# A change to a kernel

A Trainium2 kernel in raw Bass. Each change is traced through the code before it is run; then its result is given, and at the end why.

## The inputs

From the reference program:

~~~python
kernel_name = 'mk_xattn_ffn_d4_seqx_r4_e9e46a'
~~~

The reference program's inputs, by name, type and shape:

~~~text
x: float32 [16, 112, 256]
ctx_1024: float32 [16, 375, 256]
mask_BxS_ik0: int32 [16, 112]
mask_1xSxS2_ff0: float32 [1, 112, 375]
L0_xattn_wq: float32 [256, 256]
L0_xattn_wk: float32 [256, 256]
L0_xattn_wv: float32 [256, 256]
L0_xattn_wo: float32 [256, 256]
L0_xattn_bq: float32 [256]
L0_xattn_bk: float32 [256]
L0_xattn_bv: float32 [256]
L0_xattn_bo: float32 [256]
L0_ffn_Wg: float32 [256, 8]
L0_ffn_W1: float32 [8, 256, 1024]
L0_ffn_b1: float32 [8, 1024]
L0_ffn_W2: float32 [8, 1024, 256]
L0_ffn_b2: float32 [8, 256]
L1_xattn_kernel_q: float32 [1, 1, 256, 256]
L1_xattn_kernel_k: float32 [1, 1, 256, 256]
L1_xattn_kernel_v: float32 [1, 1, 256, 256]
L1_xattn_bias_q: float32 [256]
L1_xattn_bias_k: float32 [256]
L1_xattn_bias_v: float32 [256]
L1_ffn_ln1_g: float32 [256]
L1_ffn_ln1_b: float32 [256]
L1_ffn_Wqkv: float32 [256, 768]
L1_ffn_Wproj: float32 [256, 256]
L1_ffn_ln2_g: float32 [256]
L1_ffn_ln2_b: float32 [256]
L1_ffn_Wgate: float32 [256, 8]
L1_ffn_W1: float32 [8, 256, 1024]
L1_ffn_b1: float32 [8, 1024]
L1_ffn_W2: float32 [8, 1024, 256]
L1_ffn_b2: float32 [8, 256]
L2_xattn_Wq: float32 [256, 1024]
L2_xattn_Wk: float32 [256, 1024]
L2_xattn_Wv: float32 [256, 1024]
L2_xattn_Wo: float32 [1024, 256]
L2_ffn_w_gate: float32 [256, 8]
L2_ffn_b_gate: float32 [8]
L2_ffn_W1: float32 [8, 256, 1024]
L2_ffn_b1: float32 [8, 1024]
L2_ffn_W2: float32 [8, 1024, 256]
L2_ffn_b2: float32 [8, 256]
L3_xattn_W_Query: float32 [256, 1024]
L3_xattn_W_Key: float32 [256, 1024]
L3_xattn_W_Value: float32 [256, 1024]
L3_xattn_W_Output: float32 [1024, 256]
L3_xattn_B_Query: float32 [1024]
L3_xattn_B_Key: float32 [1024]
L3_xattn_B_Value: float32 [1024]
L3_xattn_B_Output: float32 [256]
L3_ffn_router_w: float32 [16, 256]
L3_ffn_router_bias: float32 [16]
L3_ffn_up_proj: float32 [16, 256, 128]
L3_ffn_gate_proj: float32 [16, 256, 128]
L3_ffn_down_proj: float32 [16, 128, 256]
L3_ffn_sh_gate: float32 [256, 256]
L3_ffn_sh_up: float32 [256, 256]
L3_ffn_sh_down: float32 [256, 256]
~~~

## The kernel

This version passes the check below. Parts that the changes do not touch are left out, as marked.

~~~python
from contextlib import ExitStack
import concourse.bass as bass
from concourse import mybir
# ... lines 4 to 9 stand in the diff
B, T, D = 16, 112, 256
S, SJ, J = 375, 125, 3
P = 128
DC = D // P
H = 16
HALF = 512
CREDIT = 64
NEG = -1e30
LAYERS = 99
class Counter:
    def __init__(self, sem, start):
        self.sem, self.start = sem, start
    def at(self, n):
        return n + self.start
    def stage_over(self, n):
        self.start += n
class Batch:
    def __init__(self, i, k):
        self.n = 2 * i + k
        self.half = i + k // 2
        self.par = k % 2
        self.i, self.k = i, k
    def __add__(self, d):
        return Batch(self.i, self.k + d)
def before(b, h, d):
    return (b, h - d) if h >= d else (b + -1, h - d + H)
class Core:
    def __init__(self, nc, ctx):
        self.nc, self.ctx, self.counters = nc, ctx, {}
        self.bank = [ctx.enter_context(nc.psum_tensor(f"bank{i}", [P, HALF], F32)) for i in range(8)]
    def keep(self, name, shape, dt=F32):
        return self.ctx.enter_context(self.nc.sbuf_tensor(name, shape, dt))
    def counter(self, name):
        if name not in self.counters:
            start = 0 if name in BY_POOL_DMA else CREDIT
            self.counters[name] = Counter(self.ctx.enter_context(self.nc.semaphore(name)), start)
        return self.counters[name]
def load_start(nc, core, x_in, ident_in):
    loaded = core.counter("start_loaded")
    with nc.Block() as block:
        @block.gpsimd
        def _(pool):
            for s in core.counters.values():
                if s.start:
                    pool.sem_inc(s.sem, s.start)
            pool.memset(core.neg_half[:, :], -0.5)
            pool.memset(core.ones[:, :], 1.0)
            pool.memset(core.h_all[:, :, :], 0.0).then_inc(core.filled_sem, 1)
        @block.sync
        def _(sp):
            sp.dma_start(core.ident[:, :], ident_in).then_inc(core.start_sem, 16)
            sp.dma_start(core.x[:, :, :], x_in.rearrange("b t d -> t b d")).then_inc(core.start_sem, 16)
            sp.wait_ge(core.filled_sem, 1)
            for r in range(core.slots_in.shape[0] // (B * T)):
# ... lines 64 to 69 stand in the diff
        @block.sync
        def _(sp):
            sp.dma_start(out.rearrange("b t d -> t b d"), core.x[:, :, :]).then_inc(stored.sem, 16)
            sp.wait_ge(stored.sem, stored.at(16))
def cross_attention(nc, core, name, ctx_in, w, dh, mask=None):
# ... lines 75 to 82 left out
    G = min(H, HALF // dh)
# ... lines 84 to 99 left out
    with ctx:
        def sb(n, shape, dt=F32):
            return ctx.enter_context(nc.sbuf_tensor(f"{name}_{n}", shape, dt))
# ... lines 103 to 111 left out
        probs = [sb(f"probs{i}", [T, S]) for i in range(2)]
        probsT = [sb(f"probsT{i}", [SJ, J, T]) for i in range(2)]
        negmax = [sb(f"negmax{i}", [T, H]) for i in range(2)]
# ... lines 115 to 121 left out
        if mask:
            steps = sb("steps", [T, B], I32)
            stepsf = sb("stepsf", [T, B])
            upto = sb("upto", [T, T])
# ... lines 126 to 133 stand in the diff
        rstd_ready = core.counter("rstd_ready")
        normed_ready = core.counter("normed_ready")
        scored = core.counter("scored")
        maxed = core.counter("maxed")
        exped = core.counter("exped")
# ... lines 139 to 141 left out
        o_ready = core.counter("o_ready")
        setup_done = core.counter("setup_done")
        cums = core.counter("cums")
        made = {c: core.counter(f"made_{c}") for c in "LQKVOY"}
        taken = {c: core.counter(f"taken_{c}") for c in "LQKVOY"}
        nweights = 4 + (4 if biased else 0) + (4 if mask else 0)
        psS, psT, psO, ring = core.bank[0:2], core.bank[2:4], core.bank[4:6], core.bank[6:8]
# ... lines 149 to 194 left out
        with nc.Block() as block:
            @block.sync
            def _(sp):
# ... lines 198 to 202 left out
                if mask:
                    sp.dma_start(steps[:, :], mask["steps"]).then_inc(weights.sem, 16)
                    sp.dma_start(upto[:, :], mask["upto"]).then_inc(weights.sem, 16)
                    sp.dma_start(keys[:, :], mask["keys"].partition_broadcast(T)).then_inc(weights.sem, 16)
                    sp.dma_start(headmask[:, :], mask["headmask"]).then_inc(weights.sem, 16)
# ... lines 208 to 212 left out
                with sp.Fori(0, (B - 2) // 2) as i:
                    for k in (2, 3):
                        b = Batch(i, k)
                        sp.wait_ge(made["V"].sem, made["V"].at(count("V%d" % (NV - 1), b + -2)))
                        load(b)
            @block.tensor
            def _(pe):
                def piece(p, b, slot):
                    at, prior = slot
                    if prior:
                        kind = prior[0]
                        pe.wait_ge(taken[kind[0]].sem, taken[kind[0]].at(count(kind, prior[1])))
# ... lines 225 to 228 left out
                    elif p[0] == "Q":
                        pe.wait_ge(taken["L"].sem, taken["L"].at(count("L1", b)))
# ... lines 231 to 247 left out
                    elif p[0] == "O":
                        pe.wait_ge(o_ready.sem, o_ready.at(NG * b.n + NG))
# ... lines 250 to 261 left out
                    ins.then_inc(made[p[0]].sem, 1)
                def scores(b, h):
# ... lines 264 to 266 left out
                    if EC > 2:
                        at = h * dh % P
                        pe.matmul(psS[h % 2][0:T, 0:S], q[b.par][at:at + dh, h * dh // P, :],
# ... lines 270 to 277 stand in the diff
                        ins = pe.transpose(psT[h % 2][0:SJ, j * T:(j + 1) * T],
                                           probs[h % 2][:, j * SJ:(j + 1) * SJ], core.ident[0:T, 0:T])
                    ins.then_inc(turned.sem, 1)
                def values(b, h):
                    pe.wait_ge(probsT_ready.sem, probsT_ready.at(H * b.n + h + 1))
                    if h == 0:
                        pe.wait_ge(taken["V"].sem, taken["V"].at(NV * b.n + NV))
                    if h % G == 0:
                        pe.wait_ge(o_ready.sem, o_ready.at(NG * b.n + h // G - 1))
# ... lines 287 to 291 left out
                def heads(b, b_first, b_last):
# ... lines 293 to 302 left out
                def first(b):
                    where = first_slots()
                    for p in first_pieces:
                        at, prior = where[p]
# ... lines 307 to 327 left out
            def _(act):
                act.preload_act_table(ACT.Exp)
                act.wait_ge(weights.sem, weights.at(16 * nweights))
                def take(p, b, at):
# ... lines 332 to 334 left out
                    act.wait_ge(made[p[0]].sem, made[p[0]].at(count(p, b)))
# ... lines 336 to 345 left out
                    else:
# ... lines 347 to 351 left out
                        else:
                            ins = act.activation(oT[:, cs[0]:cs[-1] + 1, :],
                                                 bank[:, 0:len(cs) * T].rearrange("p (c t) -> p c t", t=T), ACT.Copy)
                    ins.then_inc(taken[p[0]].sem, 1)
                def heads(b, b_first, b_last):
                    where = slots(b_first)
# ... lines 358 to 364 stand in the diff
                            take(p, b + d, where[p][0] if not b_last else tails.index(p) % 2)
# ... lines 366 to 375 left out
            def _(pool):
# ... lines 377 to 386 left out
            def _(dve):
                def x_of(b):
                    return core.x[:, bass.ds(b.n, 1), :].rearrange("t a d -> t (a d)")
                def normalise_start(b):
# ... lines 391 to 394 left out
                    dve.tensor_scalar(stats[:, 8:9], stats[:, 7:8], 1e-5, None, ALU.add).then_inc(var_ready.sem, 1)
                def normalise_end(b):
                    dve.wait_ge(rstd_ready.sem, rstd_ready.at(b.n + 1))
                    dve.tensor_scalar(normed[:, :], x_of(b), stats[:, 6:7], stats[:, 9:10], ALU.subtract, ALU.mult)\
# ... lines 399 to 406 stand in the diff
                        return
                    dve.wait_ge(made[p[0]].sem, made[p[0]].at(count(p, b)))
                    if p[0] == "Y":
# ... lines 410 to 422 left out
                    else:
                        HC = P // dh
                        for c in range(EC):
                            ins = dve.scalar_tensor_tensor(
                                out=q[b.par][:, c * HC:(c + 1) * HC, :],
                                in0=bank[:, c * T:(c + 1) * T].unsqueeze(1).broadcast_to([P, HC, T]),
                                scalar=bq[:, c:c + 1], in1=headmask[:, :].unsqueeze(2).broadcast_to([P, HC, T]),
                                op0=ALU.add, op1=ALU.mult)
# ... lines 431 to 444 stand in the diff
                                    psT[h % 2][0:SJ, 0:J * T].rearrange("p (j t) -> p j t", t=T))\
                        .then_inc(probsT_ready.sem, 1)
                def divide(b, g):
                    dve.wait_ge(pv_done.sem, pv_done.at(H * b.n + (g + 1) * G))
# ... lines 449 to 451 left out
                    dve.tensor_tensor(o[:, g * G * dh:(g + 1) * G * dh].rearrange("t (h e) -> t h e", e=dh),
                                      bank[0:T, 0:G * dh].rearrange("t (h e) -> t h e", e=dh),
                                      inverse[:, g * G:(g + 1) * G].unsqueeze(2).broadcast_to([T, G, dh]),
                                      ALU.mult).then_inc(o_ready.sem, 1)
                def heads(b, b_first, b_last):
# ... lines 457 to 464 stand in the diff
                        if h == 1 and not b_last:
                            normalise_start(b + 1)
                        if h == 3 and not b_first:
# ... lines 468 to 473 stand in the diff
                            take(p, b + d, where[p][0] if not b_last else tails.index(p) % 2)
# ... lines 475 to 480 stand in the diff
                def tail(b):
                    take_probsT(b, H - 1)
# ... lines 483 to 489 left out
                if mask:
                    dve.tensor_copy(stepsf[:, :], steps[:, :]).then_inc(setup_done.sem, 1)
                    dve.wait_ge(cums.sem, cums.at(1))
                    dve.tensor_copy(last_key[:, :], psS[0][0:T, 0:B]).then_inc(setup_done.sem, 1)
# ... lines 494 to 500 left out
        for s in (scored, maxed, exped, turned, probsT_ready, pv_done):
# ... lines 502 to 507 stand in the diff
            made[c].stage_over(B * per_batch[c])
            taken[c].stage_over(B * per_batch[c])
def normalise_start(dve, stats, src, var_ready):
# ... lines 511 to 514 left out
    dve.tensor_scalar(stats[:, 8:9], stats[:, 7:8], 1e-5, None, ALU.add).then_inc(var_ready.sem, 1)
# ... lines 516 to 521 left out
def route(nc, core, name, w, E, topk, how, tile):
# ... lines 523 to 530 left out
    with ctx:
        def sb(n, shape, dt=F32):
            return ctx.enter_context(nc.sbuf_tensor(f"{name}_route_{n}", shape, dt))
# ... lines 534 to 563 left out
        to_exp, exped = core.counter("maxed"), core.counter("exped")
# ... lines 565 to 583 left out
        with nc.Block() as block:
            @block.sync
            def _(sp):
                for dst, s in loads:
                    sp.dma_start(dst[tuple([slice(None)] * len(dst.shape))], s).then_inc(weights.sem, 16)
            @block.gpsimd
            def _(pool):
# ... lines 591 to 604 left out
            def _(pe):
# ... lines 606 to 627 left out
            def _(act):
# ... lines 629 to 642 left out
            def _(dve):
# ... lines 644 to 791 left out
        def sb(n, shape, dt=F32):
            return ctx.enter_context(nc.sbuf_tensor(f"{name}_{n}", shape, dt))
# ... lines 794 to 859 left out
                def turn(t):
                    pe.wait_ge(x_here[t.par].sem, x_here[t.par].at(16 * t.half + 16))
                    pe.wait_ge(xT_taken.sem, xT_taken.at(t.n))
                    for k in range(DC):
                        for c in range(CH):
                            ins = pe.transpose(psX[k][:, c * CW:(c + 1) * CW], xs[t.par][:, c, k * P:(k + 1) * P],
                                               core.ident[0:CW, 0:CW])
                    ins.then_inc(xT_made.sem, 1)
# ... lines 868 to 956 left out
def dense_experts(nc, core, name, w, NE):
# ... lines 958 to 960 left out
    with ctx:
        def sb(n, shape, dt=F32):
            return ctx.enter_context(nc.sbuf_tensor(f"{name}_{n}", shape, dt))
# ... lines 964 to 974 left out
        with nc.Block() as block:
            @block.sync
            def _(sp):
# ... lines 978 to 991 left out
            def _(pe):
# ... lines 993 to 1021 left out
            def _(act):
                act.preload_act_table(ACT.Silu)
                def body(e):
                    for g in range(NG):
                        act.wait_ge(g_made.sem, g_made.at(NG * e.n + (g + 1)))
                        act.wait_ge(u_taken.sem, u_taken.at(NG * e.n + (g - 1)))
                        act.activation(silu[g % 2][:, :], psG[g % 2][:, 0:GT], ACT.Silu).then_inc(g_taken.sem, 1)
                pair_loop(act, body, NE)
            @block.vector
            def _(dve):
# ... lines 1032 to 1036 left out
                def add(e, g):
                    for c in range(GB):
                        b = GB * g + c
                        dve.wait_ge(y_made.sem, y_made.at(B * e.n + (b + 1)))
                        dve.scalar_tensor_tensor(out=core.x[:, b, :], in0=psY[c][0:T, 0:D],
                                                 scalar=comb[e.par][:, b:b + 1], in1=core.x[:, b, :],
                                                 op0=ALU.mult, op1=ALU.add).then_inc(y_taken.sem, 1)
# ... lines 1044 to 1059 left out
def relu_attention(nc, core, name, ctx_in, w):
    scale = float(D) ** -0.5
    ctx = ExitStack()
    with ctx:
        def sb(n, shape, dt=F32):
            return ctx.enter_context(nc.sbuf_tensor(f"{name}_{n}", shape, dt))
# ... lines 1066 to 1081 left out
        scored = core.counter("scored")
        mixed = core.counter("probsT_ready")
        made = {c: core.counter(f"made_{c}") for c in "LQKVY"}
        taken = {c: core.counter(f"taken_{c}") for c in "LQKVY"}
        loads = [(wq, w["wq"]), (wk, w["wk"]), (wv, w["wv"]), (bq, w["bq"]), (bk, w["bk"]), (bv, w["bv"]),
                 (maskT, w["maskT"])]
        psL, psQ, psK, psV, psS, psY = (core.bank[0], core.bank[1], core.bank[2:4], core.bank[4:6], core.bank[6],
# ... lines 1089 to 1096 left out
        with nc.Block() as block:
            @block.sync
            def _(sp):
# ... lines 1100 to 1112 left out
            def _(pool):
                with pool.Fori(0, B) as i:
                    pool.wait_ge(var_ready.sem, var_ready.at(i + 1))
                    pool.tensor_tensor(stats[:, 9:10], stats[:, 8:9], core.neg_half[0:T, :], ALU.pow)\
                        .then_inc(rstd_ready.sem, 1)
            @block.tensor
            def _(pe):
                pe.wait_ge(weights.sem, weights.at(16 * len(loads)))
                def keys(b):
# ... lines 1122 to 1132 left out
                    ins.then_inc(made["L"].sem, 1)
                def queries_end(b):
                    pe.wait_ge(taken["L"].sem, taken["L"].at(b.n + 1))
# ... lines 1136 to 1141 left out
                def values(b, j):
                    pe.wait_ge(taken["V"].sem, taken["V"].at(J * b.n + (j - 1)))
                    for k in range(DC):
                        pe.matmul(psV[(b.par * J + j) % 2][0:SJ, 0:D], ctxT[b.par][:, k, j * SJ:(j + 1) * SJ],
                                  wv[:, k, :], start=(k == 0), stop=False)
                    pe.matmul(psV[(b.par * J + j) % 2][0:SJ, 0:D], core.ones[0:1, 0:SJ], bv[0:1, :],
                              start=False, stop=True).then_inc(made["V"].sem, 1)
# ... lines 1149 to 1154 left out
                def heads(b, last):
# ... lines 1156 to 1171 left out
                    pe.wait_ge(taken["Y"].sem, taken["Y"].at(b.n))
# ... lines 1173 to 1175 left out
                    ins.then_inc(made["Y"].sem, 1)
                run(pe, first, heads)
            @block.scalar
            def _(act):
                act.preload_act_table(ACT.Relu)
                act.wait_ge(weights.sem, weights.at(16 * len(loads)))
                def take(b):
# ... lines 1183 to 1186 left out
                    act.wait_ge(made["L"].sem, made["L"].at(b.n + 1))
                    act.activation(hT[:, :, :], psL[:, 0:DC * T].rearrange("p (k t) -> p k t", t=T), ACT.Copy)\
                        .then_inc(taken["L"].sem, 1)
                def take_values(b, j):
                    act.wait_ge(made["V"].sem, made["V"].at(J * b.n + (j + 1)))
                    act.activation(v[b.par][:, j, :], psV[(b.par * J + j) % 2][0:SJ, 0:D], ACT.Relu)\
                        .then_inc(taken["V"].sem, 1)
                def take_queries(b):
                    act.wait_ge(made["Q"].sem, made["Q"].at(b.n + 1))
                    for c in range(DC):
                        ins = act.activation(q[b.par][:, c, :], psQ[:, c * T:(c + 1) * T], ACT.Relu, bias=bq[:, c:c + 1])
                    ins.then_inc(taken["Q"].sem, 1)
# ... lines 1199 to 1203 left out
                def heads(b, last):
                    if not last:
                        take(b + 1)
                        take_values(b + 1, 0)
                        take_queries(b + 1)
                        take_values(b + 1, 1)
                        take_values(b + 1, 2)
                run(act, first, heads)
            @block.vector
            def _(dve):
                dve.wait_ge(weights.sem, weights.at(16 * len(loads)))
                def normalise_end(b):
                    dve.wait_ge(rstd_ready.sem, rstd_ready.at(b.n + 1))
                    dve.tensor_scalar(normed[:, :], batch_row(core.x, b), stats[:, 6:7], stats[:, 9:10],
                                      ALU.subtract, ALU.mult).then_inc(normed_ready.sem, 1)
# ... lines 1219 to 1221 left out
                def heads(b, last):
                    if not last:
                        normalise_start(dve, stats, batch_row(core.x, b + 1), var_ready)
                    dve.wait_ge(scored.sem, scored.at(b.n + 1))
# ... lines 1226 to 1232 left out
                    dve.wait_ge(made["Y"].sem, made["Y"].at(b.n + 1))
                    dve.scalar_tensor_tensor(out=batch_row(core.x, b), in0=psY[0:T, 0:D], scalar=0.0,
                                             in1=batch_row(core.x, b), op0=ALU.max, op1=ALU.add)\
                        .then_inc(taken["Y"].sem, 1)
# ... lines 1237 to 1245 left out
def self_attention(nc, core, name, w):
    HG, G = 4, 4
    ctx = ExitStack()
    with ctx:
        def sb(n, shape, dt=F32):
            return ctx.enter_context(nc.sbuf_tensor(f"{name}_{n}", shape, dt))
        wqkv, wo = sb("wqkv", [P, DC, 3 * D]), sb("wo", [P, DC, D])
        gain, shift = sb("gain", [P, DC]), sb("shift", [P, DC])
        cos, sin, causal = sb("cos", [T, 16]), sb("sin", [T, 16]), sb("causal", [T, T])
        headmask = sb("headmask", [P, 8])
        stats = sb("stats", [T, 16])
# ... lines 1257 to 1272 stand in the diff
        normed_ready = core.counter("normed_ready")
        scored, maxed = core.counter("scored"), core.counter("maxed")
        exped, turned = core.counter("exped"), core.counter("turned")
        probsT_ready, pv_done = core.counter("probsT_ready"), core.counter("pv_done")
        o_ready = core.counter("o_ready")
        qk_made, rope_done = core.counter("qkv_made"), core.counter("rope_done")
        r_made = core.counter("made_K")
        keys_ready, q_ready = core.counter("taken_K"), core.counter("taken_Q")
        made = {c: core.counter(f"made_{c}") for c in "LVOY"}
        taken = {c: core.counter(f"taken_{c}") for c in "LVOY"}
        loads = [(wqkv, w["wqkv"]), (wo, w["wo"]), (gain, w["g"]), (shift, w["b"]), (cos, w["cos"]), (sin, w["sin"]),
                 (causal, w["causal"]), (headmask, w["headmask"])]
        psL, psQK, psV, psR = core.bank[0], core.bank[1], core.bank[2], core.bank[3]
# ... lines 1286 to 1298 stand in the diff
                for dst, s in loads:
                    sp.dma_start(dst[tuple([slice(None)] * len(dst.shape))], s).then_inc(weights.sem, 16)
            @block.gpsimd
            def _(pool):
                with pool.Fori(0, 2 * B) as i:
                    pool.wait_ge(var_ready.sem, var_ready.at(i + 1))
                    pool.tensor_tensor(stats[:, 9:10], stats[:, 8:9], core.neg_half[0:T, :], ALU.pow)\
                        .then_inc(rstd_ready.sem, 1)
            @block.tensor
            def _(pe):
                pe.wait_ge(weights.sem, weights.at(16 * len(loads)))
                def turn_tokens(b, before_):
                    pe.wait_ge(normed_ready.sem, normed_ready.at(b.n + 1))
                    if before_:
                        pe.wait_ge(taken["O"].sem, taken["O"].at(b.n - 2))
                    pe.wait_ge(taken["L"].sem, taken["L"].at(b.n))
# ... lines 1315 to 1327 stand in the diff
                                        start=(k == 0), stop=(k == DC - 1))
                    ins.then_inc(made["V"].sem, 1)
# ... lines 1330 to 1336 stand in the diff
                                           core.ident[0:T, 0:T])
                    ins.then_inc(r_made.sem, 1)
                def scores(b, g):
# ... lines 1340 to 1347 stand in the diff
                        ins = pe.transpose(psT[0:T, h * T:(h + 1) * T], probs[g % 2][:, h, :], core.ident[0:T, 0:T])
                    ins.then_inc(turned.sem, 1)
                def values(b, g):
# ... lines 1351 to 1356 stand in the diff
                                        start=True, stop=True)
                    ins.then_inc(pv_done.sem, 1)
                def turn_outputs(b, after):
                    pe.wait_ge(o_ready.sem, o_ready.at(b.n + 1))
                    if after:
                        pe.wait_ge(taken["L"].sem, taken["L"].at(b.n + 3))
                    for c in range(DC):
                        ins = pe.transpose(psL[:, (2 + c) * T:(3 + c) * T], o[:, c * P:(c + 1) * P], core.ident[0:T, 0:T])
# ... lines 1365 to 1400 stand in the diff
            @block.scalar
            def _(act):
                act.preload_act_table(ACT.Exp)
                act.wait_ge(weights.sem, weights.at(16 * len(loads)))
                def take_tokens(b):
                    act.wait_ge(made["L"].sem, made["L"].at(b.n + 1))
                    for k in range(DC):
                        ins = act.activation(hT[:, k, :], psL[:, k * T:(k + 1) * T], ACT.Identity,
                                             bias=shift[:, k:k + 1], scale=gain[:, k:k + 1])
                    ins.then_inc(taken["L"].sem, 1)
                def take_values(b):
                    act.wait_ge(made["V"].sem, made["V"].at(b.n + 1))
# ... lines 1413 to 1419 stand in the diff
                    act.activation(oT[:, :, :], psL[:, 2 * T:4 * T].rearrange("p (c t) -> p c t", t=T), ACT.Copy)\
                        .then_inc(taken["O"].sem, 1)
                def exps(b, g):
# ... lines 1423 to 1429 stand in the diff
                    act.wait_ge(turned.sem, turned.at(HG * b.n + (g + 1)))
# ... lines 1431 to 1461 stand in the diff
                def norm_1(b):
                    normalise_start(dve, stats, batch_row(core.x, b), var_ready)
                def norm_2(b):
                    y = batch_row(core.y, b)
                    normalised(b, 1, y, batch_row(core.x, b))
                    dve.drain()
                    normalise_start(dve, stats, y, var_ready)
                def norm_3(b):
                    normalised(b, 2, normed[:, :], batch_row(core.y, b)).then_inc(normed_ready.sem, 1)
                def rotate(b):
# ... lines 1472 to 1479 left out
                    dve.tensor_tensor(turned_q[:, :, :], turned_q[:, :, :], turned_by[:, :, :], ALU.add)\
                        .then_inc(rope_done.sem, 1)
                def spread_keys(b):
# ... lines 1483 to 1498 stand in the diff
                    dve.reciprocal(inverse[:, :], sums[b.par][:, :])
                    dve.drain()
                    dve.tensor_tensor(o[:, :].rearrange("t (h e) -> t h e", e=16),
                                      psO[0:T, 0:D].rearrange("t (h e) -> t h e", e=16),
                                      inverse[:, :].unsqueeze(2).broadcast_to([T, H, 16]), ALU.mult)\
                        .then_inc(o_ready.sem, 1)
                def add(b):
                    dve.wait_ge(made["Y"].sem, made["Y"].at(b.n + 1))
                    y, x = batch_row(core.y, b), batch_row(core.x, b)
                    dve.tensor_tensor(y, psR[0:T, 0:D], y, ALU.add).then_inc(taken["Y"].sem, 1)
# ... lines 1509 to 1545 stand in the diff
            s.stage_over(B)
        for s in (scored, maxed, exped, turned, probsT_ready, pv_done):
            s.stage_over(HG * B)
def decoder(nc, a, out):
    with ExitStack() as ctx:
        core = Core(nc, ctx)
# ... lines 1552 to 1557 stand in the diff
        core.gate = core.keep("gate", [T, 2, B])
        core.slot_in, core.slot_out = core.keep("slot_in", [T, 2, B], U32), core.keep("slot_out", [T, 2, B], U32)
        core.eid = core.keep("eid", [1, 32], I32)
        core.y = core.keep("y", [T, B, D])
        core.hT_all = core.keep("hT_all", [P, DC, B * T])
        core.comb = core.keep("comb", [T, B, 18])
        core.filled_sem = ctx.enter_context(nc.semaphore("filled_sem"))
        core.zeroed_sem = ctx.enter_context(nc.semaphore("zeroed_sem"))
        core.slots_in = nc.dram_tensor("slots_in", [4 * B * T, D], F32, kind="Internal").ap()
        core.slots_out = nc.dram_tensor("slots_out", [TILES["L0"] * TILE, D], F32, kind="Internal").ap()
        core.consts, core.tiles = a, TILES
# ... lines 1569 to 1582 left out
SIGNALS = (["start_loaded", "stored", "weights", "ctx_here0", "ctx_here1", "var_ready", "rstd_ready", "normed_ready",
# ... lines 1584 to 1590 stand in the diff
    l3 = {n: a["L3_" + n] for n in ("wq", "wk", "wv", "wo", "bq", "bk", "bv", "bo")}
    m = {n: a[n] for n in ("steps", "upto", "keys", "headmask")}
# ... lines 1593 to 1694 left out
~~~

## The check

Each version is built for the chip and then run in the instruction-level simulator with its race detector on. The run must end, and the outputs must be finite and agree with the reference within bounds. A version can fail by a data race, a semaphore race, a deadlock, NaN or inf, wrong values, a read of memory that it has not written, or a refusal by the build. The simulator fills memory that was never written with NaN and refuses most reads of bytes that still belong to an earlier tile. The race detector takes semaphore waits and drains, with what follows from them, as order. Queue order serves between TensorE's matmuls and transposes, except in the row-tile case below; on another engine it does not order a compute instruction's write after an earlier compute instruction's read, whatever the distance. It also counts as data races, when nothing orders them, two engines on one PSUM bank and 32-partition quadrant, reads included; two matmuls from different row tiles of one tiling mode into one bank and quadrant; and two Pool instructions in which different Q7 cores both read or both write the same 16 partitions, the cores being counted from each operand's start partition. A wait on an engine's compute instruction covers its earlier compute instructions. Most reads of SBUF or PSUM bytes last written under another tensor's name are refused, padding included.

## Change 1, to the kernel above

~~~diff
--- before.py
+++ after.py
@@ -4,6 +4,7 @@
 F32 = mybir.dt.float32
 I32 = mybir.dt.int32
 U32 = mybir.dt.uint32
+BF16 = mybir.dt.bfloat16
 ALU = mybir.AluOpType
 ACT = mybir.ActivationFunctionType
 AX = mybir.AxisListType.X
@@ -64,6 +65,10 @@
                 sp.dma_start(core.slots_in[r * B * T:(r + 1) * B * T, :].rearrange("(t b) d -> t b d", b=B),
                              core.h_all[:, :, :]).then_inc(core.zeroed_sem, 16)
             sp.wait_ge(core.start_sem, 32)
+        @block.vector
+        def _(dve):
+            dve.wait_ge(core.start_sem, 32)
+            dve.tensor_copy(core.ident_b[:, :], core.ident[:, :])
 def store_end(nc, core, out):
     stored = core.counter("stored")
     with nc.Block() as block:
@@ -126,8 +131,8 @@
             last_key = sb("last_key", [T, B])
             keys = sb("keys", [T, S])
             headmask = sb("headmask", [P, P // dh])
-            barred = [sb(f"barred{i}", [T, S]) for i in range(2)]
-            masked = [sb(f"masked{i}", [T, S]) for i in range(2)]
+            barred = [sb(f"barred{i}", [T, S], BF16) for i in range(2)]
+            barred_ready = core.counter("barred_ready")
         weights = core.counter("weights")
         ctx_here = [core.counter(f"ctx_here{i}") for i in range(2)]
         var_ready = core.counter("var_ready")
@@ -270,8 +275,12 @@
                                   kT[b.par][at:at + dh, h * dh // P, :], start=True, stop=True)\
                             .then_inc(scored.sem, 1)
                     else:
+                        if h == 0:
+                            pe.wait_ge(barred_ready.sem, barred_ready.at(b.n + 1))
+                        pe.matmul(psS[h % 2][0:T, 0:S], core.ident_b[0:T, 0:T], barred[b.par][:, :],
+                                  start=True, stop=False)
                         pe.matmul(psS[h % 2][0:T, 0:S], q[b.par][:, h, :], kT[b.par][:, h * dh // P, :],
-                                  start=True, stop=True).then_inc(scored.sem, 1)
+                                  start=False, stop=True).then_inc(scored.sem, 1)
                 def turn(b, h):
                     pe.wait_ge(exped.sem, exped.at(H * b.n + h + 1))
                     for j in range(J):
@@ -358,7 +367,7 @@
                     tails = [p for p in every if p[0] in "OY"]
                     for h in range(H):
                         act.wait_ge(maxed.sem, maxed.at(H * b.n + h + 1))
-                        act.activation(probs[h % 2][:, :], masked[h % 2][:, :] if mask else psS[h % 2][0:T, 0:S],
+                        act.activation(probs[h % 2][:, :], psS[h % 2][0:T, 0:S],
                                        ACT.Exp, bias=negmax[b.par][:, h:h + 1],
                                        accum_out=sums[b.par][:, h:h + 1]).then_inc(exped.sem, 1)
                         for p, d in pieces_at(h, b_first, b_last):
@@ -399,8 +408,7 @@
                         .then_inc(normed_ready.sem, 1)
                 def bar(b):
                     dve.tensor_scalar(barred[b.par][:, :], keys[:, :], last_key[:, bass.ds(b.n, 1)], NEG,
-                                      ALU.is_gt, ALU.mult)
-                    dve.drain()
+                                      ALU.is_gt, ALU.mult).then_inc(barred_ready.sem, 1)
                 def take(p, b, at):
                     bank, m = ring[at], int(p[1])
                     if p[0] not in "YQ":
@@ -431,14 +439,8 @@
                     ins.then_inc(taken[p[0]].sem, 1)
                 def head_max(b, h):
                     dve.wait_ge(scored.sem, scored.at(H * b.n + h + 1))
-                    if mask:
-                        dve.tensor_tensor(masked[h % 2][:, :], psS[h % 2][0:T, 0:S], barred[b.par][:, :], ALU.add)
-                        dve.drain()
-                        dve.tensor_reduce(negmax[b.par][:, h:h + 1], masked[h % 2][:, :], AX, ALU.max,
-                                          negate=True).then_inc(maxed.sem, 1)
-                    else:
-                        dve.tensor_reduce(negmax[b.par][:, h:h + 1], psS[h % 2][0:T, 0:S], AX, ALU.max,
-                                          negate=True).then_inc(maxed.sem, 1)
+                    dve.tensor_reduce(negmax[b.par][:, h:h + 1], psS[h % 2][0:T, 0:S], AX, ALU.max,
+                                      negate=True).then_inc(maxed.sem, 1)
                 def take_probsT(b, h):
                     dve.wait_ge(turned.sem, turned.at(H * b.n + h + 1))
                     dve.tensor_copy(probsT[h % 2][:, :, :],
@@ -457,8 +459,6 @@
                     where = slots(b_first)
                     tails = [p for p in every if p[0] in "OY"]
                     for h in range(H):
-                        if h == 0 and mask:
-                            bar(b)
                         head_max(b, h)
                         if not (b_first and h < 1):
                             take_probsT(*before(b, h, 1))
@@ -468,6 +468,8 @@
                             divide(b + -1, NG - 1)
                         if h == 4 and not b_last:
                             normalise_end(b + 1)
+                        if h == 6 and mask and not b_last:
+                            bar(b + 1)
                         if NG == 2 and h == 11:
                             divide(b, 0)
                         for p, d in pieces_at(h, b_first, b_last):
@@ -475,6 +477,8 @@
                 def first(b):
                     normalise_start(b)
                     normalise_end(b)
+                    if mask:
+                        bar(b)
                     where = first_slots()
                     for p in first_pieces:
                         take(p, b, where[p][0])
@@ -502,6 +506,7 @@
             s.stage_over(B * H)
         o_ready.stage_over(B * NG)
         if mask:
+            barred_ready.stage_over(B)
             setup_done.stage_over(2)
             cums.stage_over(1)
         for c in "LQKVOY":
@@ -1257,16 +1262,17 @@
         normed = sb("normed", [T, D])
         hT = sb("hT", [P, DC, T])
         turned_by, turned_q = sb("turned_by", [T, 2 * H, 16]), sb("turned_q", [T, 2 * H, 16])
-        qT = sb("qT", [P, DC, T])
-        keys = sb("keys", [P, H, T])
+        qT = [sb(f"qT{i}", [P, DC, T]) for i in range(2)]
+        keys = [sb(f"keys{i}", [P, H, T]) for i in range(2)]
+        causal_b = sb("causal_b", [T, T], BF16)
         v = [sb(f"v{i}", [T, D]) for i in range(2)]
-        masked = [sb(f"masked{i}", [T, G, T]) for i in range(2)]
         probs = [sb(f"probs{i}", [T, G, T]) for i in range(2)]
         probsT = [sb(f"probsT{i}", [T, G, T]) for i in range(2)]
         negmax = [sb(f"negmax{i}", [T, H]) for i in range(2)]
         sums = [sb(f"sums{i}", [T, H]) for i in range(2)]
         inverse = sb("inverse", [T, H])
         o, oT = sb("o", [T, D]), sb("oT", [P, DC, T])
+        mask_ready = core.counter("barred_ready")
         weights = core.counter("weights")
         var_ready = core.counter("var_ready")
         rstd_ready = core.counter("rstd_ready")
@@ -1286,13 +1292,12 @@
         psS, psT, psO = core.bank[4:6], core.bank[6], core.bank[7]
         def run(engine, first, heads):
             first()
-            heads(Batch(0, 0), False, True, True)
+            heads(Batch(0, 0), False, True, True, True)
             with engine.Fori(0, (B - 4) // 2) as i:
-                heads(Batch(i, 1), True, True, True)
-                heads(Batch(i, 2), True, True, True)
-            heads(Batch(0, B - 3), True, True, True)
-            heads(Batch(0, B - 2), True, True, False)
-            heads(Batch(0, B - 1), True, False, False)
+                heads(Batch(i, 1), True, True, True, True)
+                heads(Batch(i, 2), True, True, True, True)
+            for n in range(B - 3, B):
+                heads(Batch(0, n), True, n + 1 < B, n + 2 < B, n + 3 < B)
         with nc.Block() as block:
             @block.sync
             def _(sp):
@@ -1315,13 +1320,14 @@
                     for k in range(DC):
                         ins = pe.transpose(psL[:, k * T:(k + 1) * T], normed[:, k * P:(k + 1) * P], core.ident[0:T, 0:T])
                     ins.then_inc(made["L"].sem, 1)
-                def project(b):
+                def project_qk(b):
                     pe.wait_ge(taken["L"].sem, taken["L"].at(b.n + 1))
                     pe.wait_ge(rope_done.sem, rope_done.at(b.n))
                     for k in range(DC):
                         ins = pe.matmul(psQK[0:T, 0:2 * D], hT[:, k, :], wqkv[:, k, 0:2 * D],
                                         start=(k == 0), stop=(k == DC - 1))
                     ins.then_inc(qk_made.sem, 1)
+                def project_v(b):
                     pe.wait_ge(taken["V"].sem, taken["V"].at(b.n))
                     for k in range(DC):
                         ins = pe.matmul(psV[0:T, 0:D], hT[:, k, :], wqkv[:, k, 2 * D:3 * D],
@@ -1330,7 +1336,7 @@
                 def turn_rotated(b, before_):
                     pe.wait_ge(rope_done.sem, rope_done.at(b.n + 1))
                     if before_:
-                        pe.wait_ge(taken["Y"].sem, taken["Y"].at(b.n - 1))
+                        pe.wait_ge(taken["Y"].sem, taken["Y"].at(b.n - 2))
                     for c in range(2 * DC):
                         ins = pe.transpose(psR[:, c * T:(c + 1) * T],
                                            turned_q[:, c * 8:(c + 1) * 8, :].rearrange("t h e -> t (h e)"),
@@ -1340,8 +1346,11 @@
                     if g == 0:
                         pe.wait_ge(q_ready.sem, q_ready.at(b.n + 1))
                         pe.wait_ge(keys_ready.sem, keys_ready.at(b.n + 1))
-                    pe.matmul(psS[g % 2][0:T, 0:G * T], qT[:, g // 2, :], keys[:, G * g:G * g + G, :],
-                              start=True, stop=True).then_inc(scored.sem, 1)
+                    pe.wait_ge(exped.sem, exped.at(HG * b.n + (g - 1)))
+                    pe.matmul(psS[g % 2][0:T, 0:G * T], core.ident_b[0:T, 0:T],
+                              causal_b[:, :].unsqueeze(1).broadcast_to([T, G, T]), start=True, stop=False)
+                    pe.matmul(psS[g % 2][0:T, 0:G * T], qT[b.par][:, g // 2, :], keys[b.par][:, G * g:G * g + G, :],
+                              start=False, stop=True).then_inc(scored.sem, 1)
                 def turn(b, g):
                     pe.wait_ge(exped.sem, exped.at(HG * b.n + (g + 1)))
                     for h in range(G):
@@ -1351,6 +1360,7 @@
                     pe.wait_ge(probsT_ready.sem, probsT_ready.at(HG * b.n + (g + 1)))
                     if g == 0:
                         pe.wait_ge(taken["V"].sem, taken["V"].at(b.n + 1))
+                        pe.wait_ge(o_ready.sem, o_ready.at(b.n))
                     for h in range(G):
                         at = (G * g + h) * 16
                         ins = pe.matmul(psO[0:T, at:at + 16], probsT[g % 2][:, h, :], v[b.par][:, at:at + 16],
@@ -1365,36 +1375,49 @@
                     ins.then_inc(made["O"].sem, 1)
                 def output(b):
                     pe.wait_ge(taken["O"].sem, taken["O"].at(b.n + 1))
+                    pe.wait_ge(taken["Y"].sem, taken["Y"].at(b.n))
                     for c in range(DC):
                         ins = pe.matmul(psR[0:T, 0:D], oT[:, c, :], wo[:, c, :], start=(c == 0), stop=(c == DC - 1))
                     ins.then_inc(made["Y"].sem, 1)
                 def first():
-                    turn_tokens(Batch(0, 0), False)
-                    project(Batch(0, 0))
-                    turn_rotated(Batch(0, 0), False)
-                def heads(b, prior, after, after2):
+                    pe.wait_ge(mask_ready.sem, mask_ready.at(1))
+                    b = Batch(0, 0)
+                    turn_tokens(b, False)
+                    project_qk(b)
+                    project_v(b)
+                    turn_tokens(b + 1, False)
+                    turn_rotated(b, False)
+                    project_qk(b + 1)
+                    project_v(b + 1)
                     scores(b, 0)
+                    scores(b, 1)
+                def heads(b, prior, after, after2, after3):
+                    scores(b, 2)
+                    turn(b, 0)
                     if after:
-                        turn_tokens(b + 1, prior)
-                    scores(b, 1)
-                    turn(b, 0)
+                        turn_rotated(b + 1, prior)
+                    values(b, 0)
                     if prior:
                         turn_outputs(b + -1, after)
-                    values(b, 0)
+                    scores(b, 3)
+                    turn(b, 1)
+                    if after2:
+                        turn_tokens(b + 2, prior)
+                    values(b, 1)
                     if after:
-                        project(b + 1)
-                    scores(b, 2)
-                    turn(b, 1)
+                        scores(b + 1, 0)
+                    turn(b, 2)
+                    if after2:
+                        project_qk(b + 2)
+                    values(b, 2)
+                    if after:
+                        scores(b + 1, 1)
+                    turn(b, 3)
                     if prior:
                         output(b + -1)
-                    values(b, 1)
-                    scores(b, 3)
-                    turn(b, 2)
-                    values(b, 2)
-                    if after:
-                        turn_rotated(b + 1, prior)
-                    turn(b, 3)
                     values(b, 3)
+                    if after2:
+                        project_v(b + 2)
                 run(pe, first, heads)
                 turn_outputs(Batch(0, B - 1), None)
                 output(Batch(0, B - 1))
@@ -1413,7 +1436,7 @@
                     act.activation(v[b.par][:, :], psV[0:T, 0:D], ACT.Copy).then_inc(taken["V"].sem, 1)
                 def take_queries(b):
                     act.wait_ge(r_made.sem, r_made.at(b.n + 1))
-                    act.activation(qT[:, :, :], psR[:, 0:DC * T].rearrange("p (c t) -> p c t", t=T), ACT.Copy)\
+                    act.activation(qT[b.par][:, :, :], psR[:, 0:DC * T].rearrange("p (c t) -> p c t", t=T), ACT.Copy)\
                         .then_inc(q_ready.sem, 1)
                 def take_outputs(b):
                     act.wait_ge(made["O"].sem, made["O"].at(b.n + 1))
@@ -1423,7 +1446,7 @@
                     act.wait_ge(maxed.sem, maxed.at(HG * b.n + (g + 1)))
                     for h in range(G):
                         at = G * g + h
-                        ins = act.activation(probs[g % 2][:, h, :], masked[g % 2][:, h, :], ACT.Exp,
+                        ins = act.activation(probs[g % 2][:, h, :], psS[g % 2][0:T, h * T:(h + 1) * T], ACT.Exp,
                                              bias=negmax[b.par][:, at:at + 1], accum_out=sums[b.par][:, at:at + 1])
                     ins.then_inc(exped.sem, 1)
                 def take_probsT(b, g):
@@ -1431,31 +1454,39 @@
                     act.activation(probsT[g % 2][:, :, :], psT[0:T, 0:G * T].rearrange("p (h t) -> p h t", t=T),
                                    ACT.Copy).then_inc(probsT_ready.sem, 1)
                 def first():
-                    take_tokens(Batch(0, 0))
-                    take_values(Batch(0, 0))
-                    take_queries(Batch(0, 0))
-                def heads(b, prior, after, after2):
+                    b = Batch(0, 0)
+                    take_tokens(b)
+                    take_values(b)
+                    take_tokens(b + 1)
+                    take_queries(b)
+                    take_values(b + 1)
                     exps(b, 0)
+                    exps(b, 1)
+                def heads(b, prior, after, after2, after3):
+                    take_probsT(b, 0)
+                    exps(b, 2)
                     if after:
-                        take_tokens(b + 1)
-                    exps(b, 1)
-                    take_probsT(b, 0)
+                        take_queries(b + 1)
+                    take_probsT(b, 1)
                     if prior:
                         take_outputs(b + -1)
-                    if after:
-                        take_values(b + 1)
-                    exps(b, 2)
-                    take_probsT(b, 1)
                     exps(b, 3)
+                    if after2:
+                        take_tokens(b + 2)
                     take_probsT(b, 2)
                     if after:
-                        take_queries(b + 1)
+                        exps(b + 1, 0)
                     take_probsT(b, 3)
+                    if after:
+                        exps(b + 1, 1)
+                    if after2:
+                        take_values(b + 2)
                 run(act, first, heads)
                 take_outputs(Batch(0, B - 1))
             @block.vector
             def _(dve):
                 dve.wait_ge(weights.sem, weights.at(16 * len(loads)))
+                dve.tensor_copy(causal_b[:, :], causal[:, :]).then_inc(mask_ready.sem, 1)
                 def normalised(b, n, dst, src):
                     dve.wait_ge(rstd_ready.sem, rstd_ready.at(2 * b.n + n))
                     return dve.tensor_scalar(dst, src, stats[:, 6:7], stats[:, 9:10], ALU.subtract, ALU.mult)
@@ -1483,16 +1514,14 @@
                     dve.wait_ge(r_made.sem, r_made.at(b.n + 1))
                     dve.wait_ge(q_ready.sem, q_ready.at(b.n + 1))
                     for c in range(DC):
-                        ins = dve.tensor_tensor(keys[:, 8 * c:8 * c + 8, :],
+                        ins = dve.tensor_tensor(keys[b.par][:, 8 * c:8 * c + 8, :],
                                                 psR[:, (DC + c) * T:(DC + c + 1) * T].unsqueeze(1).broadcast_to([P, 8, T]),
                                                 headmask[:, :].unsqueeze(2).broadcast_to([P, 8, T]), ALU.mult)
                     ins.then_inc(keys_ready.sem, 1)
                 def group_max(b, g):
                     dve.wait_ge(scored.sem, scored.at(HG * b.n + (g + 1)))
-                    dve.tensor_tensor(masked[g % 2][:, :, :], psS[g % 2][0:T, 0:G * T].rearrange("p (h t) -> p h t", t=T),
-                                      causal[:, :].unsqueeze(1).broadcast_to([T, G, T]), ALU.add)
-                    dve.drain()
-                    dve.tensor_reduce(negmax[b.par][:, G * g:G * g + G], masked[g % 2][:, :, :], AX, ALU.max,
+                    dve.tensor_reduce(negmax[b.par][:, G * g:G * g + G],
+                                      psS[g % 2][0:T, 0:G * T].rearrange("p (h t) -> p h t", t=T), AX, ALU.max,
                                       negate=True).then_inc(maxed.sem, 1)
                 def divide(b):
                     dve.wait_ge(pv_done.sem, pv_done.at(HG * b.n + HG))
@@ -1509,37 +1538,47 @@
                     dve.drain()
                     dve.tensor_tensor(x, x, y, ALU.add)
                 def first():
-                    for b in (Batch(0, 0), Batch(0, 1)):
-                        norm_1(b)
-                        norm_2(b)
-                        if b.n == 1:
-                            dve.wait_ge(made["L"].sem, made["L"].at(1))
-                        norm_3(b)
-                    rotate(Batch(0, 0))
-                    spread_keys(Batch(0, 0))
-                def heads(b, prior, after, after2):
+                    b = Batch(0, 0)
+                    norm_1(b)
+                    norm_2(b)
+                    norm_3(b)
+                    norm_1(b + 1)
+                    norm_2(b + 1)
+                    dve.wait_ge(made["L"].sem, made["L"].at(1))
+                    norm_3(b + 1)
+                    rotate(b)
+                    spread_keys(b)
+                    rotate(b + 1)
                     group_max(b, 0)
+                    group_max(b, 1)
+                    norm_1(b + 2)
+                    norm_2(b + 2)
+                def heads(b, prior, after, after2, after3):
                     if prior:
                         divide(b + -1)
-                    group_max(b, 1)
-                    if after:
-                        rotate(b + 1)
                     group_max(b, 2)
-                    if prior:
-                        add(b + -1)
-                    if after2:
-                        norm_1(b + 2)
-                    group_max(b, 3)
-                    if after2:
-                        norm_2(b + 2)
                     if after:
                         spread_keys(b + 1)
                     if after2:
                         norm_3(b + 2)
+                    group_max(b, 3)
+                    if after3:
+                        norm_1(b + 3)
+                    if after:
+                        group_max(b + 1, 0)
+                    if after2:
+                        rotate(b + 2)
+                    if after:
+                        group_max(b + 1, 1)
+                    if after3:
+                        norm_2(b + 3)
+                    if prior:
+                        add(b + -1)
                 run(dve, first, heads)
                 divide(Batch(0, B - 1))
                 add(Batch(0, B - 1))
         weights.stage_over(16 * len(loads))
+        mask_ready.stage_over(1)
         for s in (var_ready, rstd_ready):
             s.stage_over(2 * B)
         for s in (normed_ready, o_ready, qk_made, rope_done, r_made, keys_ready, q_ready, *made.values(), *taken.values()):
@@ -1552,6 +1591,7 @@
         core.start_sem = ctx.enter_context(nc.semaphore("start_sem"))
         core.x = core.keep("x", [T, B, D])
         core.ident = core.keep("ident", [P, P])
+        core.ident_b = core.keep("ident_b", [P, P], BF16)
         core.neg_half = core.keep("neg_half", [P, 1])
         core.ones = core.keep("ones", [P, P])
         core.h_all = core.keep("h_all", [T, B, D])
@@ -1584,7 +1624,7 @@
             "scored", "maxed", "exped", "turned", "probsT_ready", "pv_done", "o_ready", "setup_done", "cums",
             "kept_copy", "scattered", "w_here0", "w_here1", "y_stored0", "y_stored1"]
            + [f"{m}_{c}" for m in ("made", "taken") for c in "LQKVOYGH"] + [f"gathered{r}" for r in range(8)]
-           + ["qkv_made", "rope_done"])
+           + ["qkv_made", "rope_done", "barred_ready"])
 def STAGES(nc, core, a):
     l0 = {n: a["L0_" + n] for n in ("wq", "wk", "wv", "wo", "bq", "bk", "bv", "bo")}
     l2 = {n: a["L2_" + n] for n in ("wq", "wk", "wv", "wo")}
~~~

### Trace

1. Hunks in order.
- `BF16`; a `load_start` DVE copy `ident` → `ident_b` [128,128] bf16.
- Cross attention: `barred[2]` turns bf16, `masked` goes, counter `barred_ready` is new. `scores` seeds `psS[h%2]` with an identity matmul and accumulates q·k. Exp and `head_max` read `psS`. `bar` moves to `first` and h==6.
- Self attention: `qT[2]`, `keys[2]`, `causal_b`, `mask_ready`; `project` is split; waits are added in `scores`, `values`, `output`; `turn_rotated` waits on `b.n - 2`; PE, ACT and DVE orders are rewritten; `stage_over` and `SIGNALS` are extended.

2. New operands. `ident_b` is written after `start_sem >= 32`, which needs both loads. Its readers sit in later blocks; the block-end code is not printed. Both seed operands are bf16. Outputs are 375 and 4·112 = 448 fp32 columns, under the 512 of a bank. The seed has `start=True` and the second matmul writes the same partitions and columns, so it adds. bf16 holds -1e30 as a finite value. `causal_b` is written before `mask_ready`, on which PE's `first()` waits. Net SBUF growth in self attention is about 5 KiB per partition.

3. Cross attention. `bar(b+1)` at h==6 overwrites `barred[(b+1).par]`, last read by `scores(b-1, 15)`; DVE has since waited on `scored` for batch b, which covers it. Increments: 1 + 15 = 16 = `stage_over(B)`. The removed `dve.drain()` in `bar` is replaced by PE's wait at h==0. `first` now reads `last_key`, written in the DVE setup; lines 494 to 500 that follow it are left out. Exp reads `psS[h%2]` after `maxed`, so after DVE's read; the wait guarding PE's rewrite is the one on `exped` in `turn`, whose place before `scores` is in lines 293 to 302, left out.

4. `barred_ready` is shared under two names. Each stage adds what it increments (B or 1), so `at()` stays aligned in either order.

5. PE order in self attention, `heads(b)`: S(b,2), turn0, TR(b+1), val0, TO(b-1), S(b,3), turn1, TT(b+2), val1, S(b+1,0), turn2, QK(b+2), val2, S(b+1,1), turn3, Out(b-1), val3, PV(b+2). Flags: b=13 has after2, not after3; b=14 only after; b=15 none. TT, TR, norms and scores each total 16 batches.

6. `psS`. S(b,g) waits `exped.at(4b + g - 1)`. Group 4b+g-2 used the same bank and its exps make count 4b+g-1. For b=0, g=0 the value is start−1, already met when the stage begins. Exps follow `maxed`, so DVE's read is covered as well.

7. `turn_outputs` waits `taken["L"].at(b.n + 3)`, a constant of the passing code. Does it still fit? It is called with b−1, so it needs b+2 takes, that is `take_tokens(b+1)`. That take is in ACT `heads(b-1)`, or in `first` for b=0. It is reachable. Later TT(b+2) in `psL` waits `taken["O"].at((b+2) - 2)` = b, which is `take_outputs(b-1)`. Previously b+1 was passed and the count meant `take_outputs(b-2)`; now it matches the TO(b-1) just issued. ACT's `take_outputs(b-1)` needs only TO(b-1), which is earlier on PE. For b=14, TO(13) needs 16 takes; `take_tokens(15)` is in `heads(13)`. No cycle forms.

8. `psR`, bank 3. TR(b+1) waits `taken["Y"].at(b-1)` = `add(b-2)`, the last DVE step of `heads(b-1)`, which read Out(b-2). For b=1 the count is 0 and no output exists yet. TR(b+1) must also follow `take_queries(b)` and `spread_keys(b)`. In steady state S(b,0) waited on both earlier on PE; for b=0, `first()` ends with S(0,0) before TR(1). Out(b-1) overwrites TR(b+1)'s result: S(b+1,0) precedes it and waits `q_ready`, `keys_ready` at b+2. Out(15) waits `taken["Y"].at(15)` = `add(14)`, covering the tail where no TR intervenes. `spread_keys(b)` waits `q_ready`, so ACT's `take_queries(b)` and DVE's `spread_keys(b)` never share the bank.

9. `turned_q`, single buffer. `rotate(1)` in `first` follows `spread_keys(0)`, which waits `r_made.at(1)`, so TR(0) has read. `rotate(b+2)` follows `spread_keys(b+1)` in the same way. QK(b+2) waits `rope_done.at(b+2)` = `rotate(b+1)`, the last reader of `psQK`. The waits inside `rotate` are left out.

10. `hT`, single buffer. `take_tokens(b+2)` waits on TT(b+2), which follows QK(b+1) and PV(b+1) on PE; a wait covers earlier instructions. In `first`, TT(1) follows PV(0), so `take_tokens(1)` is ordered. QK(b+2) waits `taken["L"].at(b+3)`, and PV(b+2) comes behind it.

11. `normed`. `norm_3(b+2)` must follow TT(b+1). For b=0: TT(1) precedes S(0,0), waited on in `group_max(0,0)`. For b≥1: TT(b+1) is in `heads(b-1)` before S(b,0). Ordered by `scored`.

12. `stats`. Sequence: n1(2), n2(2), n3(2), n1(3), n2(3), n3(3). Each n3(k) reads stats after `rstd_ready`, and n1(k+1) then rewrites them on DVE. Does anything order that write after the read? In `heads`, only `group_max(b,3)` lies between, waiting on S(b,3), which precedes TT(b+2) and so carries no order from n3. Lines 511 to 514 of `normalise_start` are left out. The printed `norm_2` has `dve.drain()` before it, needed there for the read of `y`. The old `first` printed `norm_3(0)` directly followed by `norm_1(1)` and passed the same detector, so the columns first written are either disjoint or drained. The suspicion is weak but not closed by a printed line.

13. `v[b.par]`. `take_values(b+2)` overwrites the buffer `values(b,·)` reads; it waits on PV(b+2), issued after val3. PV waits `taken["V"].at(b+2)` for `psV`. In `first`, v[0] and v[1] are distinct.

14. `probs`, `probsT`, `psT`. `exps(b,2)` rewrites `probs[0]` after `take_probsT(b,0)` waited on turn0. `exps(b,3)`, `exps(b+1,0)`, `exps(b+1,1)` each follow the matching take. turn(g+1) follows val(g), which waited `probsT_ready`, so `psT` is free. `take_probsT(b,2)` waits turn2, after val0.

15. `sums`, `negmax`, `psO`, `o`. `exps(b+1,0)` writes `sums` of b−1's parity, read by `divide(b-1)`; that divide ends in `o_ready` after a drain, and val(b,0) waits `o_ready.at(b)` before S(b+1,0), which leads to `maxed`. `group_max(b+1,0)` rewrites `negmax` after S(b+1,0), which waited on later exps. `divide(b-1)` writes `o` after val(b-1,3), which follows TO(b-2). `take_outputs(b-1)` writes `oT` after TO(b-1), behind Out(b-2). `qT` and `keys` of b+1 are rewritten after TR(b+1), behind S(b-1,3).

16. Cycles. PE val0 needs `divide(b-1)`, first on DVE. TT(b+2) needs n3(b+2), behind `spread_keys(b+1)`, which needs TR(b+1) and `take_queries(b+1)`, behind `exps(b,2)`; all depend on earlier PE work. `rotate(b+2)` needs QK(b+2), whose `take_tokens(b+2)` follows `exps(b,3)`. `add(b-1)` needs Out(b-1), which waits only on earlier steps. `add` ends in an unsignalled write of `x[b-1]`; `divide`'s drain follows, and only block end reads it.

17. Weighing. No printed line gives a certain fault. Possible ones rest on unseen lines: the cross-attention `psS` rewrite, the `last_key` read, `stats`. The riskiest new access shown is the seed matmul into `psS[g % 2]` while ACT now reads that bank, closed by `pe.wait_ge(exped.sem, exped.at(HG * b.n + (g - 1)))`. The version is expected to pass, with a data race as the likeliest alternative.

Verdict before the run: it passes the check (chance of passing: 66 in 100).

### Result

The version passed the check.

## Why change 1 passed

A near version deadlocked:

~~~text
DeadlockException: Deadlock detected!
simulate(): machine quiescent with 15 timeline(s) still parked — deadlock:
  Core 0: DVE waits for PE, PE waits for DVE.
  The program has branches, so an instruction said to be still to come may never run.
  Core 0: DVE is stuck at I-4756 (RegisterAlu, just before kernel.py:1517): made_K (Sem128) is 130 and must be >= 131. PE I-3894 (Matmult, kernel.py:1341) would add 1, but comes 3 instructions after I-3891, where PE is stuck; 3 more instructions would add to it.
[cut]
~~~

From that version to this one:

~~~diff
--- before.py
+++ after.py
@@ -17,5 +17,5 @@
 CREDIT = 64
 NEG = -1e30
-LAYERS = 4
+LAYERS = 99
 class Counter:
     def __init__(self, sem, start):
@@ -1337,5 +1337,5 @@
                     pe.wait_ge(rope_done.sem, rope_done.at(b.n + 1))
                     if before_:
-                        pe.wait_ge(taken["Y"].sem, taken["Y"].at(b.n - 1))
+                        pe.wait_ge(taken["Y"].sem, taken["Y"].at(b.n - 2))
                     for c in range(2 * DC):
                         ins = pe.transpose(psR[:, c * T:(c + 1) * T],
~~~

The tightest place is bank `psR`, shared by `turn_rotated` and `output`. The change moves `turn_rotated(b + 1, prior)` ahead of `output(b + -1)` on PE, and `add(b + -1)` behind `spread_keys(b + 1)` on DVE. The last output in the bank before the transposes is therefore batch b−2's. `pe.wait_ge(taken["Y"].sem, taken["Y"].at(b.n - 2))`, called with b+1, asks for b−1 adds. That count is reached by `add(b-2)`, which ends DVE's previous trip, so the read is covered by work that can finish.

The near version kept `b.n - 1`, which asks for `add(b-1)`; it also differs in `LAYERS`, whose use is not printed. In `heads(1)` PE then waits for `add(0)`. DVE reaches that add only after `spread_keys(2)`, which waits on `r_made.at(3)` from the blocked transposes. `add(0)` also needs `output(0)`, later on PE. The message fits: `made_K` is 130 and must reach 131, which is two of three increments over an inferred start of 128. I-3894 comes 3 instructions after I-3891, as the last of `2 * DC` = 4 transposes would.

The rule comes from the code: a wait must name an increment that is not queued behind its own result. In the old order `b.n - 1` was safe, because `output(b + -1)` came before `turn_rotated`, and `add` before `spread_keys`. A chip run: not run.

The trace in hindsight. Step 8 decided it by tying the `taken["Y"]` count to `add(b-2)` in the previous trip. Step 17 named the `psS` seed as riskiest instead, and step 16's cycle list skipped this wait.

Some details are false. Step 8 says "`first()` ends with S(0,0)"; it ends with `scores(b, 1)`, and the order claimed still holds. Step 16 says "`divide`'s drain follows"; no `divide` follows the final `add(Batch(0, B - 1))`. Step 7 says `take_outputs(b-1)` "needs only TO(b-1)"; on ACT it also stands behind `take_probsT(b, 1)`, which waits on `turn(b, 1)`, and that too precedes `turn_tokens(b + 2, prior)` on PE, so still no cycle forms.

Steps 2 (`ident_b` across blocks), 3 (`psS` rewrite, `last_key`), 9 (`rotate` waits) and 12 (`stats`) rested on left-out lines, and step 12 also on the old code passing. The pass settles these doubts for the simulator only.

To carry over. When a software pipeline is deepened or reordered, recompute each kept semaphore offset with the batch actually passed in. Find the instruction that supplies that count, and check that it is not queued behind something that waits on the blocked instruction.
